# A change to a kernel

A Trainium2 kernel in raw Bass. Each change is traced through the code before it is run; then its result is given, and at the end why.

## The inputs

The reference program's inputs, by name, type and shape:

~~~text
L0_attn_x: float32 [2, 4096, 256]
L0_attn_norm_w: float32 [256]
L0_attn_in_proj_w: float32 [1024, 256]
L0_attn_conv_w: float32 [512, 1, 4]
L0_attn_conv_b: float32 [512]
L0_attn_x_proj_w: float32 [48, 512]
L0_attn_dt_proj_w: float32 [512, 16]
L0_attn_dt_proj_b: float32 [512]
L0_attn_A_log: float32 [512, 16]
L0_attn_D_param: float32 [512]
L0_attn_out_proj_w: float32 [256, 512]
L0_ffn_gate_w: float32 [8, 256]
L0_ffn_w1: float32 [8, 512, 256]
L0_ffn_w2: float32 [8, 256, 512]
L0_ffn_w3: float32 [8, 512, 256]
~~~

## The kernel

This version passes the check below. Parts that the changes do not touch are left out, as marked.

~~~python
from contextlib import ExitStack
import concourse.bass as bass
from concourse import mybir
F32 = mybir.dt.float32
ALU = mybir.AluOpType
ACT = mybir.ActivationFunctionType
AX = mybir.AxisListType
P = 128
LN_EPS = 1e-5
RMS_EPS = 1.1920928955078125e-07
JITTER2 = 0.02
def wait(eng, sem, value):
    if not isinstance(value, int) or value > 0:
        eng.wait_ge(sem, value)
def at_col(table, i):
    return table[:, i:i + 1] if isinstance(i, int) else table[:, bass.ds(i, 1)]
def build(nc, x, norm_w, inT_d, conv_w, conv_b, xpT_d, dtT_d, dt_b, A_log, D_par, outT_d, gwT_d, w1T_d, w2T_d, w3T_d, out):
    BATCH, SEQ, DM = x.shape
    DI = conv_w.shape[0]
    TAPS = conv_w.shape[2]
    NS = A_log.shape[1]
    R = dtT_d.shape[0]
    E = gwT_d.shape[1]
    HID = w1T_d.shape[2]
    T = 256
    NT = T // P
    KD = DM // P
    CH = DI // P
    IC = HID // P
    U = CH * NS // 2
    assert U == 32 and BATCH == 2 and NT == 2
    ROWS = R + 2 * NS
    BIAS_ROW = 64
    HALO = TAPS - 1
    JB = SEQ // T
    RING = 8
# ... lines 37 to 55 stand in the diff
        def sb(name, shape, dt=F32):
            return ctx.enter_context(nc.sbuf_tensor(name, shape, dt))
        def psum(name, shape, dt=F32):
            return ctx.enter_context(nc.psum_tensor(name, shape, dt))
        def sem(name):
            return ctx.enter_context(nc.semaphore(name))
        ROW = DM + 2
        part = TILES * ROW
        W = sb("W", [P, part + 8 * 1024])
        expert = KD * HID
        wt = W[:, 0:WSLOTS * 3 * expert].rearrange("p (r m) -> p r m", r=WSLOTS)
        w1 = wt[:, :, 0:expert].rearrange("p r (k i) -> p r k i", k=KD)
        w3 = wt[:, :, expert:2 * expert].rearrange("p r (k i) -> p r k i", k=KD)
# ... lines 69 to 76 stand in the diff
        xpT = sb("xpT", [P, CH, ROWS])
        dtT = sb("dtT", [BIAS_ROW + 1, DI])
        cb_row = dtT[BIAS_ROW:BIAS_ROW + 1, :]
        KDT = ROWS + 1
        gwT = sb("gwT", [P, KD, E])
        nw = sb("nw", [P, KD])
        cw = sb("cw", [P, CH, TAPS])
        dpar = sb("dpar", [P, CH])
# ... lines 85 to 87 left out
        ident = sb("ident", [P, P])
        mean = scratch[5][:, 512:576]
        vv, yy, aa = [scratch[5][:, at:at + 2 * TILES].rearrange("p (k t) -> p k t", k=2) for at in (576, 704, 832)]
        rstd = yy[:, 0, :]
# ... lines 92 to 95 left out
        nm = sb("nm", [P, TILES])
# ... lines 97 to 120 left out
        xtT = sb("xtT", [P, KD, P])
        ones = xtT[:, 0, :]
# ... lines 123 to 129 stand in the diff
        G = psum("G", [P, 2, HID])
# ... lines 131 to 151 stand in the diff
        lg = scratch[0][:, 0:TILES * E].rearrange("p (t e) -> p t e", e=E)
        lgabs = scratch[0][:, TILES * E:2 * TILES * E].rearrange("p (t e) -> p t e", e=E)
        bnst = scratch[2][:, 0:TILES * 6].rearrange("p (t k) -> p t k", k=6)
# ... lines 155 to 161 stand in the diff
        rows_v = out.rearrange("b (j r) d -> b j r d", r=T)
        out_v = out.rearrange("b (j t p) d -> b j p t d", p=P, t=NT)
        MOMENTS, FINISH, NEWTON = 8, 4, 4
# ... lines 165 to 171 stand in the diff
            for _ in range(k):
                j, b = (j, 0) if b else (j - 1, 1)
                if isinstance(j, int) and j < 0:
# ... lines 175 to 194 left out
        def tiles_at(j, b, v, stage):
            known = isinstance(j, int)
            for k in range(PER):
                at = k * 2 * U // PER + stage
                if at == U * b + v and not (known and (j < J0 or j == JB - 2 and k >= LAST or j == JB - 1)):
                    return (j - J0) * PER + k, k
# ... lines 201 to 230 stand in the diff
        block = ctx.enter_context(nc.Block())
        @block.sync
        def _(sp):
            def load_x(j, b):
                n = number(j, b)
                sp.wait_ge(s_inT, 16)
                if isinstance(n, int) and n < 3:
                    wait(sp, s_xn, 2 * n)
# ... lines 239 to 241 left out
            def reload_x(j, b):
                n = number(j, b)
                sp.wait_ge(s_inT, 16)
# ... lines 245 to 253 left out
            def load_b(j, b, r):
# ... lines 255 to 257 left out
                wait(sp, s_dbu, 32 * n + 4 * (r + 1 - BRING))
                sp.dma_start(bbc[:, r % BRING], b_dram[b][2 * r:2 * r + 2, :].partition_broadcast(P)).then_inc(s_b[r % BRING], 16)
            def store_out(j, b):
                sp.wait_ge(s_res, number(j, b) + 1)
                sp.dma_start(out_v[b, j], res).then_inc(s_mamba, 16)
            def first_weights(g):
                e = sp.value_load(at_col(eid[0:1, :], g), min_val=0, max_val=E - 1)
                for to, src in ((w1, w1T_d), (w3, w3T_d), (w2, w2T_d)):
                    sp.dma_start(to[:, g], src[bass.ds(e, 1)].rearrange("a (k p) i -> p (a k) i", p=P)).then_inc(s_w[g], 16)
            def load_weights(g, r, to, src, free):
                e = sp.value_load(at_col(eid[0:1, :], g), min_val=0, max_val=E - 1)
# ... lines 269 to 281 stand in the diff
                    sp.dma_start(x_all[:, n // 2, n % 2, :, 0:DM], x_v[n % 2, n // 2]).then_inc(s_xall[g], 16)
# ... lines 283 to 288 stand in the diff
            for g in range(3, len(XGROUPS)):
                load_all(g)
            load_x(0, 1)
# ... lines 292 to 311 stand in the diff
                for v in range(32):
                    if v % 4 == 0 and v // 4 + LEAD < 8:
# ... lines 314 to 321 stand in the diff
                        store_out(*prv)
                    if due("result", v - 2) and nxt and after(*nxt):
# ... lines 324 to 338 stand in the diff
            run(sp, step)
            reload_x(JB - 1, 1)
            store_out(JB - 1, 1)
            sp.wait_ge(s_bst, 16 * 2 * JB)
            sp.wait_ge(s_mamba, 16 * 2 * JB)
# ... lines 344 to 370 stand in the diff
                pool.wait_ge(s_mamba, 16 * (n + 1))
                pool.dma_start(rows_v[n % 2, n // 2], moe_dram[n * T:(n + 1) * T, :], accum_op=ALU.add,
                               max_dma_last_dim=4 * 4 * DM).then_inc(s_add, 16)
            def make_dbu(blk, v):
# ... lines 375 to 379 left out
                if q == 0:
                    wait(pool, s_htr, g - RING + 2)
                    wait(pool, s_carry, NS * n + s + 1 - RING // 2)
# ... lines 383 to 389 left out
            def w_minus_1(j, b):
                pool.tensor_scalar(tmpA[:, :, :], tmpB[:, :, :], 1.0, -1.0, ALU.add, ALU.add).then_inc(s_wm, 1)
            def correction(j, b):
                n = number(j, b)
                pool.wait_ge(s_wm, n + 1)
                pool.tensor_tensor(tmpA[:, :, :], tmpB[:, :, :], tmpA[:, :, :], ALU.subtract).then_inc(s_corr, 1)
            def make_delta(j, b):
# ... lines 397 to 399 left out
                pool.tensor_tensor(delta[:, b], delta[:, b], tmpA[:, :, :], ALU.add).then_inc(s_delta, 1)
# ... lines 401 to 404 left out
            pool.memset(ident[:, :], 0.0).then_inc(s_id, 1)
            pool.wait_ge(s_id, 1)
            pool.affine_select(out=ident[:, :], in_=ident[:, :], compare_op=ALU.not_equal, fill=1.0, base=0,
                               pattern=[[-1, P]], channel_multiplier=1).then_inc(s_id, 1)
            pool.memset(ones[:, :], 1.0).then_inc(s_id, 1)
            pool.wait_ge(s_id, 3)
# ... lines 411 to 417 stand in the diff
            pool.wait_ge(s_id, 6)
            pool.memset(one_row, 1.0).then_inc(s_id, 1)
            pool.wait_ge(s_id, 7)
            pool.memset(dtT[0:ROWS, :], 0.0).then_inc(s_id, 1)
# ... lines 422 to 431 stand in the diff
            w_minus_1(0, 0)
            correction(0, 0)
# ... lines 434 to 437 left out
            def step(j, b):
                nxt = after(j, b)
                for v in range(32):
                    if nxt and due("wm", v):
# ... lines 442 to 447 stand in the diff
                        make_dbu(nxt, v + AHEAD - 32)
                    if nxt:
# ... lines 450 to 452 left out
                            correction(*nxt)
                        if due("delta", v):
# ... lines 455 to 465 stand in the diff
            add_result(2 * JB - 1)
        @block.scalar
        def _(act):
            def dispatch_T(i):
# ... lines 470 to 475 stand in the diff
                act.activation(yy[:, :, lo:TILES], vv[:, :, lo:TILES], ACT.Ln).then_inc(s_rs0, 1)
            def first_rsqrt_exp():
                lo = EARLY * NT
                act.wait_ge(s_rs0, 1)
                act.activation(yy[:, :, lo:TILES], yy[:, :, lo:TILES], ACT.Exp, scale=-0.5).then_inc(s_rs0, 1)
# ... lines 481 to 488 stand in the diff
                    act.activation(xr[:, t, :], xraw[:, t, :], ACT.Identity, bias=at_col(nrs, q),
                                   scale=at_col(rs, q)).then_inc(s_xn, 1)
            def residual(j, b):
                n = number(j, b)
                act.wait_ge(s_xres, 16 * (n + 1))
                for t in range(NT):
                    q = NT * n + t
                    act.activation(xraw[:, t, :], xraw[:, t, :], ACT.Identity, bias=at_col(nm, q),
                                   scale=at_col(onep, q)).then_inc(s_oacc, 1)
            def evacuate_rT(j, b):
                n = number(j, b)
                act.wait_ge(s_tr, n + 1)
                wait(act, s_zmm, 2 * (n - 1))
                act.copy(xrT[:, b], FB[:, :, :]).then_inc(s_xT, 1)
            def logits():
                act.wait_ge(s_plg, TILES)
                act.copy(lg[:, :, :], LG).then_inc(s_lg, 1)
                act.activation(lgabs[:, :, :], LG, ACT.Abs).then_inc(s_lg, 1)
            def route_exp():
                act.wait_ge(s_nd, 1)
                act.activation(scratch[3], scratch[3], ACT.Exp, scale=-1.0).then_inc(s_rexp, 1)
            def tile_step(j, b, v):
                if at := tiles_at(j, b, v, XT_COPY):
                    g, k = at
# ... lines 513 to 523 stand in the diff
                    g, k = at
# ... lines 525 to 532 stand in the diff
                wait(act, s_sp, 2 * n)
                wait(act, s_halo, 2 * n)
# ... lines 535 to 540 left out
            def copy_xs(j, b, q):
                n = number(j, b)
                act.wait_ge(s_xsmm, 2 * n + q + 1)
                src = FA if q else FB
                act.copy(xs[:, 2 * q:2 * q + 2, HALO:HALO + T], src[:, :, :]).then_inc(s_xs, 1)
            def tanh_u(j, b, q):
                n = number(j, b)
                act.wait_ge(s_conv, 2 * n + q + 1)
                wait(act, s_z, 2 * (n - 1))
                act.activation(tmpB[:, 2 * q:2 * q + 2, :], (FA if q else FB)[:, :, :], ACT.Tanh,
                               scale=0.5).then_inc(s_tu, 1)
# ... lines 552 to 580 left out
            def tanh_z(j, b, q):
# ... lines 582 to 585 left out
                act.activation(tmpB[:, 2 * q:2 * q + 2, :], (FA if q else FB)[:, :, :], ACT.Tanh,
                               scale=0.5).then_inc(s_tz, 1)
            def make_da(blk, v):
# ... lines 589 to 592 left out
                wait(act, s_scan, 32 * n + v - 1)
# ... lines 594 to 601 left out
            def front(j, b):
# ... lines 603 to 609 left out
                copy_xdbc(j, b)
                abs_dt(j, b, 0)
# ... lines 612 to 629 stand in the diff
            act.activation(nega[:, :, :], alog[:, :, :], ACT.Exp).then_inc(s_nega, 1)
            front(0, 0)
            first_rsqrt()
            copy_cT(0, 0)
# ... lines 634 to 639 stand in the diff
                for v in range(32):
                    if v < 31:
# ... lines 642 to 644 left out
                    if v % 2 == 0:
# ... lines 646 to 651 stand in the diff
                        if v == LOGITS:
                            logits()
                        if v == ROUTE:
# ... lines 655 to 690 left out
        def _(dve):
# ... lines 692 to 715 left out
            def refine(lo, hi):
                to = slice(lo, hi)
                dve.wait_ge(s_rs0, 2)
# ... lines 719 to 722 left out
            def tables(lo, hi):
                to = slice(lo, hi)
                chain(dve.tensor_copy(rs[:, to], yy[:, 1, to]))
                chain(dve.scalar_tensor_tensor(out=nm[:, to], in0=mean[:, to], scalar=-1.0, in1=yy[:, 0, to],
                                               op0=ALU.mult, op1=ALU.mult))
# ... lines 728 to 737 stand in the diff
                done += 1
                ins.then_inc(s_route, 1)
                dve.wait_ge(s_route, done)
            def four(i):
                return scratch[i].rearrange("p (w t e) -> p w t e", w=2, e=E)
            def route():
# ... lines 744 to 747 left out
                diff, diffc, equal, keep, onehot, tmp = (four(i) for i in (2, 3, 4, 5, 6, 7))
                link(dve.memset(starts, 1.0))
                link(dve.memset(sv[:, :, 0:1], 0.0))
                dve.wait_ge(s_lg, 2)
# ... lines 752 to 758 left out
                dve.tensor_scalar(scratch[3], scratch[2], 0.0, None, ALU.max).then_inc(s_nd, 1)
# ... lines 760 to 771 left out
                link(dve.scalar_tensor_tensor(out=scratch[6][:, 512:1024], in0=count, scalar=1.0,
                                              in1=scratch[4][:, 512:1024], op0=ALU.is_equal, op1=ALU.mult))
                dve.wait_ge(s_rexp, 1)
                link(dve.tensor_tensor(scratch[7], scratch[3], scratch[5], ALU.mult))
                total = scratch[3][:, 0:2 * TILES]
                link(dve.tensor_reduce(total, scratch[7].rearrange("p (q e) -> p q e", e=E), AX.X, ALU.add))
# ... lines 778 to 784 stand in the diff
                for w in range(2):
                    link(dve.tensor_copy(bye[:, :, w, :], oh[:, w].rearrange("p t e -> p e t")))
                starts = scratch[7]
                link(dve.memset(starts, 1.0))
                link(dve.memset(starts.rearrange("p (e q) -> p e q", e=E)[:, :, 0:1], 0.0))
# ... lines 790 to 793 left out
                dve.wait_ge(s_route, done)
                dve.tensor_copy(small[:, 1, :], small[:, 0, :]).then_inc(s_tot, 1)
                dve.wait_ge(s_cnt, 1)
# ... lines 797 to 801 left out
                link(dve.tensor_tensor(small[:, 6, :], small[:, 5, :], small[:, 4, :], ALU.subtract))
                link(dve.scalar_tensor_tensor(out=small[:, 7, :], in0=small[:, 6, :], scalar=float(P),
                                              in1=small[:, 2, :], op0=ALU.mult, op1=ALU.add))
                add = small[:, 7, :].unsqueeze(2).to_broadcast([P, E, 2 * TILES])
                link(dve.tensor_tensor(rank_e, rank_e, add, ALU.add))
# ... lines 807 to 822 stand in the diff
                    dve.wait_ge(s_th, g + 1)
                    dve.scalar_tensor_tensor(out=ha[:, :], in0=ha[:, :], scalar=1.0, in1=G[:, 0, :],
                                             op0=ALU.add, op1=ALU.mult).then_inc(s_a2, 1)
            def tile_ha(j, b, v):
                if at := tiles_at(j, b, v, MULT):
                    g, k = at
                    dve.wait_ge(s_h3, g + 1)
                    dve.wait_ge(s_a2, g + 1)
                    dve.tensor_tensor(ha[:, :], ha[:, :], G[:, 1, :], ALU.mult).then_inc(s_ha, 1)
            def silu_u(j, b, q):
                n = number(j, b)
                dve.wait_ge(s_tu, 2 * n + q + 1)
                wait(dve, s_ymm, 2 * (n - 1))
                dve.scalar_tensor_tensor(out=u2[:, b, 2 * q:2 * q + 2, :], in0=tmpB[:, 2 * q:2 * q + 2, :], scalar=1.0,
                                         in1=(FA if q else FB)[:, :, :], op0=ALU.add, op1=ALU.mult).then_inc(s_u, 1)
            def relu_ln(j, b, q):
                n = number(j, b)
                dve.wait_ge(s_ln, n + 1)
                dve.scalar_tensor_tensor(out=delta[:, b, 2 * q:2 * q + 2, :], in0=(FA if q else FB)[:, :, :], scalar=0.0,
                                         in1=lnw[:, 2 * q:2 * q + 2, :], op0=ALU.max, op1=ALU.add).then_inc(s_sp, 1)
# ... lines 843 to 865 left out
            def silu_z(j, b, q):
                n = number(j, b)
                dve.wait_ge(s_tz, 2 * n + q + 1)
                wait(dve, s_omm, NT * n)
                dve.scalar_tensor_tensor(out=zs[:, 2 * q:2 * q + 2, :], in0=tmpB[:, 2 * q:2 * q + 2, :], scalar=1.0,
                                         in1=(FA if q else FB)[:, :, :], op0=ALU.add, op1=ALU.mult).then_inc(s_z, 1)
# ... lines 872 to 877 left out
            def result(j, b):
# ... lines 879 to 881 left out
                wait(dve, s_mamba, 16 * n)
                dve.tensor_tensor(res, FA[:, :, :], xraw[:, :, :], ALU.add).then_inc(s_res, 1)
            stats(0)
# ... lines 885 to 895 stand in the diff
                              ALU.mult).then_inc(s_prep, 1)
            for at, to, by in ((0, R, 0.5), (R, R + NS, 0.25), (R + NS, ROWS, 0.5)):
                dve.tensor_scalar(xpT[:, :, at:to], xpT[:, :, at:to], by, None, ALU.mult).then_inc(s_prep, 1)
            dve.wait_ge(s_nega, 1)
            dve.tensor_scalar(nega[:, :, :], nega[:, :, :], -1.0, None, ALU.mult).then_inc(s_prep, 1)
            dve.tensor_scalar(hdpar[:, :], dpar[:, :], 0.5, None, ALU.mult).then_inc(s_prep, 1)
            dve.wait_ge(s_prep, KD + 6)
            dve.tensor_tensor(dskip[:, :, :], ident[:, :].unsqueeze(1).to_broadcast([P, CH, P]),
                              hdpar[:, :].unsqueeze(2).to_broadcast([P, CH, P]), ALU.mult).then_inc(s_prep, 1)
            dve.wait_ge(s_outT, 16)
# ... lines 906 to 913 left out
            moments(EARLY * NT, TILES)
            for q in range(2):
# ... lines 916 to 923 stand in the diff
                for v in range(32):
                    scan(j, b, v)
                    if u := lagged(j, b, v, LAG):
# ... lines 927 to 937 stand in the diff
                        if q := due("gate_y", v, 2):
# ... lines 939 to 957 left out
        def _(pe):
# ... lines 959 to 984 left out
            def in_proj(b, q, half):
                dst = FA if q else FB
                for c in range(2):
                    at = half * DI + (2 * q + c) * P
# ... lines 989 to 1010 left out
            def conv(j, b, c):
# ... lines 1012 to 1015 left out
                dst = (FA if q else FB)[:, c % 2, :]
# ... lines 1017 to 1045 left out
            def transpose_h(blk, u):
# ... lines 1047 to 1051 left out
                wait(pe, s_acc, 32 * n + u - 1)
# ... lines 1053 to 1055 left out
            def y_mm(j, b, q):
# ... lines 1057 to 1059 left out
                dst = FA if q else FB
# ... lines 1061 to 1064 left out
                for m in range(2):
                    c = 2 * q + m
                    for k in range(NT):
                        i = pe.matmul(dst[:, m, k * P:(k + 1) * P], yT[:, b, k, c * P:(c + 1) * P], ident[:, :],
                                      start=False, stop=True, skip_group_check=True)
                i.then_inc(s_ymm, 1)
            def count_ranks():
                pe.wait_ge(s_tot, 1)
# ... lines 1073 to 1085 stand in the diff
                    pe.wait_ge(s_xtT, g + 1)
                    pe.wait_ge(s_w[k % WSLOTS], 48 * filled(j, b, v, H1))
                    wait(pe, s_yo, g)
# ... lines 1089 to 1092 left out
                    i.then_inc(s_h1, 1)
                if at := tiles_at(j, b, v, H3):
# ... lines 1095 to 1099 left out
                    i.then_inc(s_h3, 1)
                if at := tiles_at(j, b, v, Y):
                    g, k = at
                    pe.wait_ge(s_ha, g + 1)
# ... lines 1104 to 1106 left out
                    i.then_inc(s_y2, 1)
# ... lines 1108 to 1115 left out
            pe.wait_ge(s_id, 10)
            transpose_x(0, 0)
            pe.wait_ge(s_prep, KD)
# ... lines 1119 to 1124 stand in the diff
            pe.wait_ge(s_prep, KD + 4)
            xproj_mm(0, 0)
# ... lines 1127 to 1130 left out
            def step(j, b):
                nxt = after(j, b)
                prv = before(j, b)
                for v in range(32):
# ... lines 1135 to 1137 left out
                    if 0 <= unit(j, b, v) - 2 < PAIRS:
                        dispatch_logits(unit(j, b, v) - 2)
                    if unit(j, b, v) < PAIRS:
# ... lines 1141 to 1146 stand in the diff
                        if q := due("y", v, 2):
                            y_mm(*prv, q - 1)
# ... lines 1149 to 1205 left out
~~~

## The check

Each version is built for the chip and then run in the instruction-level simulator with its race detector on. The run must end, and the outputs must be finite and agree with the reference within bounds. A version can fail by a data race, a semaphore race, a deadlock, NaN or inf, wrong values, a read of memory that it has not written, or a refusal by the build. The simulator fills memory that was never written with NaN and refuses most reads of bytes that still belong to an earlier tile.

## Change 1, to the kernel above

~~~diff
--- before.py
+++ after.py
@@ -37,19 +37,18 @@
     AHEAD = 3
     LAG = 4
     ZROWS = 2
-    ZSTEP = 2
+    ONEHOTS = 8
     TILES = BATCH * SEQ // P
     SLOTTED = TILES * 2 + E
-    J0 = 3
-    PER = 12
-    WSLOTS = 4
+    J0 = 1
+    PER = 10
+    WSLOTS = 5
     BRING = 4
     LEAD = 2
-    META = 4
+    META = 5
     PAIRS = TILES // NT
     EARLY = 2
-    NPRE = 8
-    LOW_TILES = TILES + TILES // 2
+    NPRE = 2
     NTILES = 2 * TILES + E - 1
     LAST = NTILES - PER * (JB - 2 - J0)
     with ExitStack() as ctx:
@@ -69,8 +68,8 @@
         w2 = wt[:, :, 2 * expert:3 * expert].rearrange("p r (k h) -> p r k h", k=IC)
         xall = W[:, 0:part].rearrange("p (t d) -> p t d", t=TILES)
         late = W[:, WSLOTS * 3 * expert:part]
-        xt = late[:, 0:DM]
-        yo = late[:, DM:3 * DM].rearrange("p (r d) -> p r d", r=2)
+        xt = late[:, 0:2 * ROW].rearrange("p (r d) -> p r d", r=2)
+        yo = late[:, 2 * ROW:2 * ROW + 2 * DM].rearrange("p (r d) -> p r d", r=2)
         scratch = [W[:, part + i * 1024:part + (i + 1) * 1024] for i in range(8)]
         inT = sb("inT", [P, KD, 2 * DI])
         outT = sb("outT", [P, CH, DM])
@@ -123,7 +122,10 @@
         below = xtT[:, 1, :]
         fill = sb("fill", [P, ZROWS * ROW])
         ha = fill[:, 0:HID]
-        meta = sb("meta", [P, META, 2])
+        token = sb("token", [P, META], mybir.dt.uint32)
+        weight = sb("weight", [P, META, 2])
+        tokens = sb("tokens", [P, 2 * TILES], mybir.dt.int32)
+        spare = sb("spare", [P, 1])
         zs = sb("zs", [P, CH, T])
         DA = psum("DA", [P, 2, 2, T])
         HT = psum("HT", [P, NT, DI])
@@ -131,21 +133,22 @@
         FA = psum("FA", [P, 2, T])
         FB = psum("FB", [P, 2, T])
         b_dram = nc.dram_tensor("b_dram", (2, NS, T), F32).ap()
-        xbuf = nc.dram_tensor("xbuf", (SLOTTED * P, ROW), F32).ap()
+        xn_dram = nc.dram_tensor("xn_dram", (TILES * P + P, ROW), F32).ap()
         moe_dram = nc.dram_tensor("moe_dram", (TILES * P + P, DM), F32).ap()
         (s_par, s_prep, s_id, s_x, s_xres, s_xn, s_oacc, s_tr, s_xT, s_xsmm, s_zmm, s_xs, s_halo, s_conv, s_tu,
          s_u, s_xpmm, s_xdbc, s_bst, s_btmm, s_ct, s_dtmm, s_abs, s_et, s_wm, s_ln, s_sp, s_corr, s_delta, s_du,
          s_da, s_dbu, s_scan, s_carry, s_htr, s_acc, s_ymm, s_tz, s_z, s_y, s_omm, s_res,
-         s_mamba, s_zsrc, s_zfill, s_stats, s_rstd, s_nrm, s_inT, s_outT, s_nega, s_rs0, s_ptr, s_pev, s_plg, s_lg, s_nd, s_rexp,
-         s_route, s_tot, s_cnt, s_slot, s_disp, s_xt, s_xtr, s_xtT, s_h1, s_h3, s_th, s_a2, s_ha,
-         s_y2, s_yo, s_sc, s_mz, s_add, s_gate, s_iota, s_disp2) = [sem(n) for n in """
+         s_mamba, s_zsrc, s_xnd, s_stats, s_rstd, s_nrm, s_inT, s_outT, s_nega, s_rs0, s_ptr, s_pev, s_plg, s_lg, s_nd, s_rexp,
+         s_route, s_tot, s_cnt, s_slot, s_oh, s_xtr, s_xtT, s_h1, s_h3, s_th, s_a2, s_ha,
+         s_y2, s_yo, s_sc, s_mz, s_add, s_gate, s_iota, s_inv, s_gt, s_ix, s_idx, s_nw, s_bias) = [sem(n) for n in """
             s_par s_prep s_id s_x s_xres s_xn s_oacc s_tr s_xT s_xsmm s_zmm s_xs s_halo s_conv s_tu
             s_u s_xpmm s_xdbc s_bst s_btmm s_ct s_dtmm s_abs s_et s_wm s_ln s_sp s_corr s_delta s_du
             s_da s_dbu s_scan s_carry s_htr s_acc s_ymm s_tz s_z s_y s_omm s_res
-            s_mamba s_zsrc s_zfill s_stats s_rstd s_nrm s_inT s_outT s_nega s_rs0 s_ptr s_pev s_plg s_lg s_nd s_rexp
-            s_route s_tot s_cnt s_slot s_disp s_xt s_xtr s_xtT s_h1 s_h3 s_th s_a2 s_ha
-            s_y2 s_yo s_sc s_mz s_add s_gate s_iota s_disp2""".split()]
+            s_mamba s_zsrc s_xnd s_stats s_rstd s_nrm s_inT s_outT s_nega s_rs0 s_ptr s_pev s_plg s_lg s_nd s_rexp
+            s_route s_tot s_cnt s_slot s_oh s_xtr s_xtT s_h1 s_h3 s_th s_a2 s_ha
+            s_y2 s_yo s_sc s_mz s_add s_gate s_iota s_inv s_gt s_ix s_idx s_nw s_bias""".split()]
         s_w = [sem(f"s_w{i}") for i in range(WSLOTS)]
+        s_xt = [sem(f"s_xt{i}") for i in range(2)]
         s_b = [sem(f"s_b{i}") for i in range(BRING)]
         XGROUPS = [(0, 2), (2, 4)] + [(n, n + 4) for n in range(4, 2 * JB, 4)]
         s_xall = [sem(f"s_xall{i}") for i in range(len(XGROUPS))]
@@ -155,7 +158,14 @@
         pxT = scratch[6].rearrange("p (k d t) -> p k d t", k=2, d=KD)
         zrow = fill[:, :].rearrange("p (r d) -> p r d", d=ROW)
         gate = scratch[1][:, 0:2 * TILES]
-        slot = scratch[6][:, 512:512 + 2 * TILES].bitcast(mybir.dt.uint32)
+        onehot = W[:, part + 4 * 1024:part + 4 * 1024 + ONEHOTS * (P + SLOTTED)].rearrange("p (r c) -> p r c", r=ONEHOTS)
+        hi, lo, tokv = [scratch[1][:, at:at + 2 * TILES] for at in (128, 256, 384)]
+        hi_i = scratch[1][:, 512:512 + 2 * TILES].bitcast(mybir.dt.int32)
+        slot_i = scratch[1][:, 640:640 + 2 * TILES].bitcast(mybir.dt.int32)
+        its = scratch[2][:, 0:SLOTTED]
+        idxf, index, second_of, first_of = [scratch[0][:, at * SLOTTED:(at + 1) * SLOTTED] for at in range(4)]
+        index = index.bitcast(mybir.dt.uint32)
+        INV = G[:, 1, 0:SLOTTED]
         LG = G[:, 1, :].rearrange("p (t e) -> p t e", e=E)
         PX = G[:, 0, :].rearrange("p (d t) -> p d t", d=KD)
         x_v = x.rearrange("b (j t p) d -> b j p t d", p=P, t=NT)
@@ -165,7 +175,8 @@
         EARLY_DONE = EARLY * NT + MOMENTS + FINISH
         LATE_MOMENTS = EARLY_DONE + (TILES - EARLY * NT) + MOMENTS
         NPREP = KD + 8
-        NPAR = 16 * 9
+        NCLEAR = 16 * (TILES // ZROWS + 2)
+        NPAR = 16 * 6
         def number(j, b):
             return j * 2 + b
         def before(j, b, k=1):
@@ -201,30 +212,30 @@
                 if at - 2 * U == U * b + v and not (known and (j <= J0 or j == JB - 1)):
                     return (j - J0 - 1) * PER + k, k
             return None
-        def filled(j, b, v, stage):
+        def filled(j, b, v, stage, ring=WSLOTS):
             for k in range(PER):
                 at = k * 2 * U // PER + stage
                 if at == U * b + v:
-                    return (j - J0) * (PER // WSLOTS) + k // WSLOTS + 1
+                    return (j - J0) * (PER // ring) + k // ring + 1
                 if at - 2 * U == U * b + v:
-                    return (j - J0 - 1) * (PER // WSLOTS) + k // WSLOTS + 1
-        ADD_FROM = 26
+                    return (j - J0 - 1) * (PER // ring) + k // ring + 1
+        ADD_FROM = 50
         def add_slot(j, b, v):
             at = (j - JB + 2) * 2 * U + U * b + v - ADD_FROM if isinstance(j, int) and j >= JB - 2 else -1
-            return at // 3 if at >= 0 and at % 3 == 0 and at // 3 < 2 * JB - 1 else None
+            return at // 2 if at >= 0 and at % 2 == 0 and at // 2 < 2 * JB - 1 else None
         SLOTS = {"z": 0, "tanh_z": 2, "silu_z": 3, "y": 4, "gate_y": 7, "out": 8, "oacc": 9, "result": 11,
                  "normalise": 5, "transpose": 8, "copy_xT": 10, "xs0": 10, "xs1": 12, "copy_xs0": 12, "copy_xs1": 14,
                  "conv": 13, "tanh_u0": 15, "silu_u0": 16, "tanh_u1": 17, "silu_u1": 18, "x_proj": 18, "copy_xdbc": 20,
                  "dt": 20, "abs": 22, "exp": 24, "ln": 25, "sp": 26, "wm": 26, "corr": 26, "delta": 28, "du": 28,
                  "cT": 28, "copy_cT": 30}
         LOGITS, ROUTE = 2, 3
-        DISPATCH = 8
         def unit(j, b, v):
             return U * number(j, b) + v if isinstance(j, int) else 2 * U * JB
         def second(j, b):
             return isinstance(j, int) and number(j, b) == 1
-        XT, XT_COPY, H1, H3, TANH, A2, MULT, Y, YO, SCATTER = 0, 2, 2, 3, 4, 5, 5, 5, 7, 9
-        W1_LOAD, W3_LOAD, W2_LOAD = 6, 7, 9
+        INDEX, GATHER = 0, 1
+        XT, XT_COPY, H1, H3, TANH, A2, MULT, Y, YO, SCATTER = 5, 7, 7, 8, 9, 10, 10, 10, 12, 14
+        W1_LOAD, W3_LOAD, W2_LOAD = 11, 12, 14
         def due(name, v, parts=1):
             k = v - SLOTS[name]
             return k + 1 if 0 <= k < parts else 0
@@ -269,13 +280,6 @@
                 sp.wait_ge(s_inT, 16)
                 sp.wait_ge(free, g - WSLOTS + 1)
                 sp.dma_start(to[:, r], src[bass.ds(e, 1)].rearrange("a (k p) i -> p (a k) i", p=P)).then_inc(s_w[r], 16)
-            def load_tile(g, r):
-                wait(sp, s_xtr, g)
-                src = xbuf.rearrange("(g p) d -> g p d", p=P)[g]
-                sp.dma_start(xt[:, :], src[:, 0:DM]).then_inc(s_xt, 16)
-                if not isinstance(g, int) or g >= META:
-                    sp.wait_ge(s_sc, 16 * (g - META + 1))
-                sp.dma_start(meta[:, r, :], src[:, DM:ROW]).then_inc(s_xt, 16)
             x_all = xall.rearrange("p (j b t) d -> p j b t d", b=BATCH, t=NT)
             def load_all(g):
                 for n in range(*XGROUPS[g]):
@@ -283,6 +287,11 @@
             sp.dma_start(xraw[:, :, :], x_v[0, 0]).then_inc(s_x, 16)
             load_all(0)
             sp.dma_start(inT[:, :, :], inT_d.rearrange("(k p) n -> p k n", p=P)).then_inc(s_inT, 16)
+            sp.wait_ge(s_id, 10)
+            sp.dma_start(cb_row.rearrange("o (c p) -> o c p", p=P),
+                         conv_b.rearrange("p c -> c p").unsqueeze(0), allow_slow_non_contiguous=True).then_inc(s_bias, 16)
+            sp.dma_start(dtT[ROWS:KDT, :].rearrange("o (c p) -> o c p", p=P),
+                         dt_b.rearrange("p c -> c p").unsqueeze(0), allow_slow_non_contiguous=True).then_inc(s_bias, 16)
             load_all(1)
             load_all(2)
             sp.dma_start(outT[:, :, :], outT_d.rearrange("(c p) n -> p c n", p=P)).then_inc(s_outT, 16)
@@ -292,20 +301,19 @@
             store_b(0, 0)
             for r in range(LEAD):
                 load_b(0, 0, r)
-            zrows = xbuf.rearrange("(g r p) d -> g p r d", p=P, r=ZROWS)
             mrows = moe_dram[0:TILES * P, :].rearrange("(g p r) d -> g p r d", p=P, r=ZROWS)
-            def clear(j, b, v):
-                i = U * number(j, b) + v
-                if i == 0:
-                    sp.wait_ge(s_zsrc, 2)
-                for g in range(ZSTEP * i, ZSTEP * i + ZSTEP):
-                    if g < SLOTTED // ZROWS:
-                        sp.dma_start(zrows[g], zrow).then_inc(s_zfill, 16)
-                g = i - U * 2
-                if 0 <= g < TILES // ZROWS:
-                    sp.dma_start(mrows[g], zrow[:, :, 0:DM]).then_inc(s_mz, 16)
-                if g == TILES // ZROWS:
+            xn_rows = xn_dram[0:TILES * P, :].rearrange("(g t p) d -> g p t d", p=P, t=8)
+            def clear(g):
+                if g == 0:
+                    sp.wait_ge(s_zsrc, 1)
+                    sp.dma_start(xn_dram[TILES * P:TILES * P + P, :], zrow[:, 0, :]).then_inc(s_mz, 16)
+                sp.dma_start(mrows[g], zrow[:, :, 0:DM]).then_inc(s_mz, 16)
+                if g == TILES // ZROWS - 1:
                     sp.dma_start(moe_dram[TILES * P:TILES * P + P, :], zrow[:, 0, 0:DM]).then_inc(s_mz, 16)
+            def store_normalised():
+                sp.wait_ge(s_gate, 2)
+                for g in range(TILES // 8):
+                    sp.dma_start(xn_rows[g], xall[:, 8 * g:8 * g + 8, :]).then_inc(s_xnd, 16)
             def step(j, b):
                 nxt = after(j, b)
                 prv = before(j, b)
@@ -314,8 +322,8 @@
                         load_b(j, b, v // 4 + LEAD)
                     elif v % 4 == 0 and nxt:
                         load_b(*nxt, v // 4 + LEAD - 8)
-                    if isinstance(j, int) and number(j, b) < 4:
-                        clear(j, b, v)
+                    if unit(j, b, v) < TILES // ZROWS:
+                        clear(unit(j, b, v))
                     if v == SLOTS["transpose"] and prv:
                         reload_x(*prv)
                     if due("result", v - 1) and prv:
@@ -324,15 +332,12 @@
                         load_x(*after(*nxt))
                     if due("copy_xdbc", v - 1) and nxt:
                         store_b(*nxt)
-                    if unit(j, b, v) == U * 5 + 12:
-                        sp.wait_ge(s_disp, 16 * LOW_TILES)
-                        sp.wait_ge(s_disp2, 16 * (2 * TILES - LOW_TILES))
-                        sp.wait_ge(s_slot, 2)
-                        load_tile(0, 0)
-                    if (g := unit(j, b, v) - U * 5 - 13) >= 0 and g % 4 == 0 and g // 4 < WSLOTS:
-                        first_weights(g // 4)
-                    if (at := tiles_at(j, b, v, XT + 1)) and not (isinstance(at[0], int) and at[0] == NTILES - 1):
-                        load_tile(at[0] + 1, (at[1] + 1) % META)
+                    if unit(j, b, v) == U + ROUTE + 1:
+                        store_normalised()
+                        sp.wait_ge(s_xnd, 16 * (TILES // 8))
+                        sp.wait_ge(s_slot, 1)
+                        for g in range(WSLOTS):
+                            first_weights(g)
                     for stage, to, src, free in ((W1_LOAD, w1, w1T_d, s_h1), (W3_LOAD, w3, w3T_d, s_h3), (W2_LOAD, w2, w2T_d, s_y2)):
                         if (at := tiles_at(j, b, v, stage)) and not (isinstance(at[0], int) and at[0] + WSLOTS >= NTILES):
                             load_weights(at[0] + WSLOTS, at[1] % WSLOTS, to, src, free)
@@ -344,27 +349,27 @@
             sp.wait_ge(s_add, 16 * 2 * JB)
         @block.gpsimd
         def _(pool):
-            def dispatch(i):
-                if i == 0:
-                    pool.wait_ge(s_slot, 1)
-                    pool.wait_ge(s_zfill, 16 * (SLOTTED // ZROWS))
-                    pool.wait_ge(s_nrm, TILES)
-                if i == TILES:
-                    pool.wait_ge(s_disp, 16 * TILES)
-                    pool.tensor_copy(xall[:, :, DM + 1], gate[:, TILES:2 * TILES]).then_inc(s_gate, 1)
-                    pool.wait_ge(s_gate, 1)
-                pool.indirect_dma_start(xbuf[:, :], bass.IndirectOffsetOnAxis(ap=slot[:, i:i + 1], axis=0),
-                                        xall[:, i % TILES, :], None
-                                        ).then_inc(s_disp if i < LOW_TILES else s_disp2, 16)
+            def choose(g, r):
+                if isinstance(g, int) and g == 0:
+                    pool.wait_ge(s_idx, 1)
+                pool.tensor_copy(token[:, r:r + 1], at_col(index, g)).then_inc(s_ix, 1)
+            def gather_ready(g):
+                pool.wait_ge(s_ix, g + 1)
+                if not isinstance(g, int) or g > 1:
+                    pool.wait_ge(s_xtr, g - 1)
+                    pool.wait_ge(s_gt, 2 * (g - 1))
+            def gather(g, k):
+                if isinstance(g, int) and g == 0:
+                    pool.wait_ge(s_xnd, 16 * (TILES // 8))
+                    pool.wait_ge(s_mz, NCLEAR)
+                pool.indirect_dma_start(xt[:, k % 2, :], None, xn_dram[:, :],
+                                        bass.IndirectOffsetOnAxis(ap=token[:, k % META:k % META + 1], axis=0)).then_inc(s_xt[k % 2], 16)
             def scatter_ready(g):
                 pool.wait_ge(s_yo, g + 1)
                 wait(pool, s_sc, 16 * g)
-            def scatter(g, r):
-                if isinstance(g, int) and g == 0:
-                    pool.wait_ge(s_mz, 16 * (TILES // ZROWS + 1))
-                index = meta[:, r, 0:1].bitcast(mybir.dt.uint32)
-                pool.indirect_dma_start(moe_dram[:, :], bass.IndirectOffsetOnAxis(ap=index, axis=0),
-                                        yo[:, r % 2, :], None, compute_op=ALU.add).then_inc(s_sc, 16)
+            def scatter(g, k):
+                pool.indirect_dma_start(moe_dram[:, :], bass.IndirectOffsetOnAxis(ap=token[:, k % META:k % META + 1], axis=0),
+                                        yo[:, k % 2, :], None, compute_op=ALU.add).then_inc(s_sc, 16)
             def add_result(n):
                 if n == 0:
                     pool.wait_ge(s_sc, 16 * NTILES)
@@ -411,7 +416,7 @@
             pool.affine_select(out=below[:, :], in_=ones[:, :], compare_op=ALU.is_gt, fill=0.0, base=0,
                                pattern=[[1, P]], channel_multiplier=-1).then_inc(s_id, 1)
             pool.iota(eid[:, :], [[1, SLOTTED]], base=0, channel_multiplier=0).then_inc(s_iota, 1)
-            pool.iota(xall[:, :, DM].bitcast(mybir.dt.int32), [[P, TILES]], base=0, channel_multiplier=1).then_inc(s_iota, 1)
+            pool.iota(tokens[:, :], [[TILES * P, 2], [P, TILES]], base=1, channel_multiplier=1).then_inc(s_iota, 1)
             pool.memset(mhalf, -0.5).then_inc(s_id, 1)
             pool.wait_ge(s_id, 5)
             pool.memset(xdbc[32:64, :], 1.0).then_inc(s_id, 1)
@@ -422,10 +427,7 @@
             pool.wait_ge(s_id, 8)
             pool.memset(halo[:, :, :, :], 0.0).then_inc(s_id, 1)
             pool.memset(carry[:, :, :, :], 0.0).then_inc(s_id, 1)
-            spare = zrow[:, :, DM].bitcast(mybir.dt.int32)
             pool.memset(fill[:, :], 0.0).then_inc(s_zsrc, 1)
-            pool.wait_ge(s_zsrc, 1)
-            pool.iota(spare, [[0, ZROWS]], base=TILES * P, channel_multiplier=1).then_inc(s_zsrc, 1)
             pool.wait_ge(s_stats, EARLY * NT + MOMENTS)
             pool.tensor_tensor(yy[:, :, 0:EARLY * NT], vv[:, :, 0:EARLY * NT], mhalf, ALU.pow).then_inc(s_rstd, 1)
             exp_ready(0, 0)
@@ -442,6 +444,8 @@
                         exp_ready(*nxt)
                     if at := tiles_at(j, b, v, SCATTER):
                         scatter_ready(at[0])
+                    if at := tiles_at(j, b, v, GATHER):
+                        gather_ready(at[0])
                     if v + AHEAD < 32:
                         make_dbu((j, b), v + AHEAD)
                     elif nxt:
@@ -455,11 +459,12 @@
                             make_delta(*nxt)
                         if due("du", v):
                             make_du(*nxt)
-                    i = unit(j, b, v) - U - DISPATCH
-                    if 0 <= i < 2 * TILES:
-                        dispatch(i)
+                    if at := tiles_at(j, b, v, GATHER):
+                        gather(at[0], at[1])
+                    if at := tiles_at(j, b, v, INDEX):
+                        choose(at[0], at[1] % META)
                     if at := tiles_at(j, b, v, SCATTER):
-                        scatter(at[0], at[1] % META)
+                        scatter(at[0], at[1])
                     if (i := add_slot(j, b, v)) is not None:
                         add_result(i)
             run(pool, step)
@@ -470,6 +475,10 @@
                 act.wait_ge(s_ptr, i + 1)
                 wait(act, s_plg, NT * (i - 1))
                 act.copy(pxT[:, i % 2], PX).then_inc(s_pev, 1)
+            def normalise_all(i):
+                for q in range(NT * i, NT * i + NT):
+                    act.activation(xall[:, q, 0:DM], xall[:, q, 0:DM], ACT.Identity, bias=at_col(nm, q),
+                                   scale=at_col(rstd, q)).then_inc(s_nrm, 1)
             def first_rsqrt():
                 lo = EARLY * NT
                 act.wait_ge(s_stats, LATE_MOMENTS)
@@ -481,8 +490,6 @@
             def normalise(j, b):
                 n = number(j, b)
                 act.wait_ge(s_x, 16 * (n + 1))
-                if isinstance(n, int) and n == EARLY:
-                    act.wait_ge(s_stats, LATE_MOMENTS + NEWTON + FINISH)
                 wait(act, s_delta, n)
                 for t in range(NT):
                     q = NT * n + t
@@ -513,11 +520,18 @@
                     act.wait_ge(s_xtr, g + 1)
                     wait(act, s_h3, g)
                     act.copy(xtT[:, :, :], G[:, 1, 0:DM].rearrange("p (k t) -> p k t", k=KD)).then_inc(s_xtT, 1)
+                    r = k % META
+                    act.wait_ge(s_idx, 1)
+                    act.activation(weight[:, r, 0:1], xt[:, k % 2, DM + 1:ROW], ACT.Identity,
+                                   scale=at_col(second_of, g)).then_inc(s_gt, 1)
+                    act.wait_ge(s_gt, 2 * g + 1)
+                    act.activation(weight[:, r, 1:2], xt[:, k % 2, DM:DM + 1], ACT.Identity, bias=weight[:, r, 0:1],
+                                   scale=at_col(first_of, g)).then_inc(s_gt, 1)
                 if at := tiles_at(j, b, v, TANH):
                     g, k = at
                     act.wait_ge(s_h1, g + 1)
                     if isinstance(g, int) and g == 0:
-                        act.wait_ge(s_mz, 16 * (TILES // ZROWS + 1))
+                        act.wait_ge(s_mz, NCLEAR)
                     wait(act, s_y2, g)
                     act.activation(ha[:, :], G[:, 0, :], ACT.Tanh, scale=0.5).then_inc(s_th, 1)
                 if at := tiles_at(j, b, v, YO):
@@ -525,8 +539,9 @@
                     act.wait_ge(s_y2, g + 1)
                     if not isinstance(g, int) or g > 1:
                         act.wait_ge(s_sc, 16 * (g - 1))
+                    act.wait_ge(s_gt, 2 * g + 2)
                     act.activation(yo[:, k % 2, :], G[:, 0, 0:DM], ACT.Identity,
-                                   scale=meta[:, k % META, 1:2]).then_inc(s_yo, 1)
+                                   scale=weight[:, k % META, 1:2]).then_inc(s_yo, 1)
             def halo_in(j, b):
                 n = number(j, b)
                 wait(act, s_conv, 2 * n)
@@ -612,18 +627,14 @@
                 abs_dt(j, b, 1)
                 exp_dt(j, b)
                 ln_dt(j, b)
-            for dst, src in ((nw, norm_w), (dpar, D_par)):
-                act.dma_start(dst[:, :], src).then_inc(s_par, 16)
+            act.dma_start(nw[:, :], norm_w).then_inc(s_nw, 16)
             act.dma_start(cw[:, :, :], conv_w.rearrange("(c p) o k -> p c (o k)", p=P)).then_inc(s_par, 16)
             act.dma_start(alog[:, :, :], A_log.rearrange("(c p) s -> p c s", p=P)).then_inc(s_par, 16)
             act.dma_start(xpT[:, :, :], xpT_d.rearrange("(c p) r -> p c r", p=P)).then_inc(s_par, 16)
-            act.dma_start(gwT[:, :, :], gwT_d.rearrange("(k p) e -> p k e", p=P)).then_inc(s_par, 16)
+            act.dma_start(dpar[:, :], D_par).then_inc(s_par, 16)
             act.wait_ge(s_id, 10)
             act.dma_start(dtT[0:R, :], dtT_d).then_inc(s_par, 16)
-            act.dma_start(dtT[ROWS:KDT, :].rearrange("o (c p) -> o c p", p=P),
-                          dt_b.rearrange("p c -> c p").unsqueeze(0), allow_slow_non_contiguous=True).then_inc(s_par, 16)
-            act.dma_start(cb_row.rearrange("o (c p) -> o c p", p=P),
-                          conv_b.rearrange("p c -> c p").unsqueeze(0), allow_slow_non_contiguous=True).then_inc(s_par, 16)
+            act.dma_start(gwT[:, :, :], gwT_d.rearrange("(k p) e -> p k e", p=P)).then_inc(s_par, 16)
             act.wait_ge(s_stats, EARLY_DONE)
             normalise(0, 0)
             act.wait_ge(s_par, NPAR)
@@ -634,6 +645,9 @@
             first_rsqrt_exp()
             act.wait_ge(s_prep, NPREP)
             make_da((0, 0), 0)
+            act.wait_ge(s_stats, LATE_MOMENTS + NEWTON + FINISH)
+            for i in range(NPRE):
+                normalise_all(i)
             def step(j, b):
                 nxt = after(j, b)
                 prv = before(j, b)
@@ -646,6 +660,8 @@
                         if u := lagged(j, b, v // 2, 1, NS):
                             keep_carry(*u)
                     tile_step(j, b, v)
+                    if unit(j, b, v) + NPRE < PAIRS:
+                        normalise_all(unit(j, b, v) + NPRE)
                     if 0 <= unit(j, b, v) - 1 < PAIRS:
                         dispatch_T(unit(j, b, v) - 1)
                     if second(j, b):
@@ -728,10 +744,6 @@
                 chain(dve.scalar_tensor_tensor(out=nrs[:, to], in0=mean[:, to], scalar=-1.0, in1=yy[:, 1, to],
                                                op0=ALU.mult, op1=ALU.mult))
                 chain(dve.tensor_scalar(onep[:, to], yy[:, 0, to], 1.0, None, ALU.add))
-            def normalise_all(i):
-                for q in range(NT * i, NT * i + NT):
-                    dve.tensor_scalar(xall[:, q, 0:DM], xall[:, q, 0:DM], at_col(mean, q), at_col(rstd, q),
-                                      ALU.subtract, ALU.mult).then_inc(s_nrm, 1)
             done = 0
             def link(ins):
                 nonlocal done
@@ -778,7 +790,9 @@
                 twice = scratch[3][:, 2 * TILES:4 * TILES]
                 link(dve.tensor_scalar(twice, total, 2.0, None, ALU.mult))
                 link(dve.reciprocal(gate[:, :], twice))
-                link(dve.tensor_copy(xall[:, :, DM + 1], gate[:, 0:TILES]))
+                for w in range(2):
+                    dve.wait_ge(s_route, done)
+                    dve.tensor_copy(xall[:, :, DM + w], gate[:, w * TILES:(w + 1) * TILES]).then_inc(s_gate, 1)
             def place():
                 bye = scratch[4].rearrange("p (e w t) -> p e w t", e=E, w=2)
                 oh = four(6)
@@ -807,16 +821,36 @@
                 link(dve.scalar_tensor_tensor(out=rank, in0=rank, scalar=-1.0, in1=scratch[4], op0=ALU.add, op1=ALU.mult))
                 where = scratch[3][:, 0:2 * TILES]
                 link(dve.tensor_reduce(where, rank.rearrange("p (e q) -> p q e", e=E), AX.X, ALU.add))
-                dve.tensor_copy(slot[:, :], where).then_inc(s_slot, 1)
-                its = scratch[2][:, 0:SLOTTED]
+                link(dve.tensor_copy(slot_i, where))
+                link(dve.tensor_single_scalar(hi_i, slot_i, 7, ALU.logical_shift_right))
+                link(dve.tensor_copy(hi, hi_i))
+                link(dve.scalar_tensor_tensor(out=lo, in0=hi, scalar=-float(P), in1=where, op0=ALU.mult, op1=ALU.add))
                 dve.wait_ge(s_iota, 2)
                 cmp = W[:, part + 5 * 1024:part + 5 * 1024 + SLOTTED * E].rearrange("p (i e) -> p i e", e=E)
+                link(dve.tensor_copy(tokv, tokens[:, :]))
                 link(dve.tensor_copy(its, eid[:, :]))
                 link(dve.tensor_tensor(cmp, its.unsqueeze(2).to_broadcast([P, SLOTTED, E]),
                                        small[:, 5, :].unsqueeze(1).to_broadcast([P, SLOTTED, E]), ALU.is_ge))
                 link(dve.tensor_reduce(scratch[3][:, 0:SLOTTED], cmp, AX.X, ALU.add))
-                dve.wait_ge(s_slot, 1)
                 dve.tensor_scalar(eid[:, :], scratch[3][:, 0:SLOTTED], float(E - 1), None, ALU.min).then_inc(s_slot, 1)
+            def invert():
+                for q in range(2 * TILES):
+                    wait(dve, s_inv, q - ONEHOTS + 1)
+                    dve.tensor_scalar(onehot[:, q % ONEHOTS, 0:P], its[:, 0:P], lo[:, q:q + 1], None,
+                                      ALU.is_equal).then_inc(s_oh, 1)
+                    dve.tensor_scalar(onehot[:, q % ONEHOTS, P:P + SLOTTED], its, hi[:, q:q + 1], tokv[:, q:q + 1],
+                                      ALU.is_equal, ALU.mult).then_inc(s_oh, 1)
+                dve.wait_ge(s_inv, 2 * TILES)
+                absent = scratch[3][:, 0:SLOTTED]
+                link(dve.tensor_scalar(absent, INV, 0.0, None, ALU.is_equal))
+                link(dve.tensor_scalar(second_of, INV, TILES * P + 0.5, None, ALU.is_ge))
+                link(dve.tensor_scalar(first_of, second_of, -1.0, 1.0, ALU.mult, ALU.add))
+                link(dve.scalar_tensor_tensor(out=idxf, in0=second_of, scalar=-float(TILES * P), in1=INV,
+                                              op0=ALU.mult, op1=ALU.add))
+                link(dve.tensor_scalar(spare[:, :], tokv[:, 0:1], float(TILES * P), None, ALU.add))
+                link(dve.scalar_tensor_tensor(out=idxf, in0=absent, scalar=spare[:, 0:1], in1=idxf,
+                                              op0=ALU.mult, op1=ALU.add))
+                dve.tensor_scalar(index, idxf, -1.0, None, ALU.add).then_inc(s_idx, 1)
             def tile_a2(j, b, v):
                 if at := tiles_at(j, b, v, A2):
                     g, k = at
@@ -885,11 +919,12 @@
             moments(0, EARLY * NT)
             dve.wait_ge(s_rstd, 1)
             tables(0, EARLY * NT)
-            dve.wait_ge(s_par, NPAR)
+            dve.wait_ge(s_nw, 16)
             dve.wait_ge(s_inT, 16)
             for k in range(KD):
                 dve.tensor_scalar(inT[:, k, :], inT[:, k, :], nw[:, k:k + 1], None, ALU.mult).then_inc(s_prep, 1)
             dve.wait_ge(s_id, 10)
+            dve.wait_ge(s_par, NPAR)
             dve.tensor_tensor(cwd[:, :, :, :].rearrange("p c k i -> p (c k) i"),
                               ident[:, :].unsqueeze(1).to_broadcast([P, CH * TAPS, P]),
                               cw[:, :, :].rearrange("p c k -> p (c k)").unsqueeze(2).to_broadcast([P, CH * TAPS, P]),
@@ -916,8 +951,6 @@
                 relu_ln(0, 0, q)
             refine(EARLY * NT, TILES)
             tables(EARLY * NT, TILES)
-            for i in range(NPRE):
-                normalise_all(i)
             def step(j, b):
                 nxt = after(j, b)
                 prv = before(j, b)
@@ -927,11 +960,10 @@
                         add_state(*u)
                     tile_a2(j, b, v)
                     tile_ha(j, b, v)
-                    if unit(j, b, v) + NPRE < PAIRS:
-                        normalise_all(unit(j, b, v) + NPRE)
                     if second(j, b) and v == ROUTE:
                         route()
                         place()
+                        invert()
                     if prv:
                         if q := due("silu_z", v, 2):
                             silu_z(*prv, q - 1)
@@ -1073,13 +1105,18 @@
                 pe.wait_ge(s_lg, 2)
                 pe.matmul(G[:, 0, 0:E], below[:, :], small[:, 1, :], start=True, stop=True)
                 pe.matmul(G[:, 0, E:2 * E], ones[:, :], small[:, 1, :], start=True, stop=True).then_inc(s_cnt, 1)
+            def invert():
+                for q in range(2 * TILES):
+                    pe.wait_ge(s_oh, 2 * q + 2)
+                    pe.matmul(INV, onehot[:, q % ONEHOTS, 0:P], onehot[:, q % ONEHOTS, P:P + SLOTTED],
+                              start=(q == 0), stop=(q == 2 * TILES - 1)).then_inc(s_inv, 1)
             def tile_step(j, b, v):
                 if at := tiles_at(j, b, v, XT):
                     g, k = at
-                    pe.wait_ge(s_xt, 32 * (g + 1))
+                    pe.wait_ge(s_xt[k % 2], 16 * filled(j, b, v, XT, 2))
                     wait(pe, s_ha, g)
                     for c in range(KD):
-                        i = pe.transpose(G[:, 1, c * P:(c + 1) * P], xt[:, c * P:(c + 1) * P], ident[:, :])
+                        i = pe.transpose(G[:, 1, c * P:(c + 1) * P], xt[:, k % 2, c * P:(c + 1) * P], ident[:, :])
                     i.then_inc(s_xtr, 1)
                 if at := tiles_at(j, b, v, H1):
                     g, k = at
@@ -1119,6 +1156,7 @@
             xs_mm(0, 0, 0)
             xs_mm(0, 0, 1)
             pe.wait_ge(s_par, NPAR)
+            pe.wait_ge(s_bias, 32)
             pe.wait_ge(s_prep, KD + 1)
             for c in range(CH):
                 conv(0, 0, c)
@@ -1141,6 +1179,7 @@
                         dispatch_T(unit(j, b, v))
                     if second(j, b) and v == ROUTE:
                         count_ranks()
+                        invert()
                     if prv:
                         if q := due("z", v, 2):
                             z_mm(*prv, q - 1)
~~~

### Trace

1. Hunks in order.
- Constants: J0 3→1, PER 12→10, WSLOTS 4→5, META 4→5, NPRE 2, ONEHOTS 8.
- `late`: `xt` gets two slots, `yo` moves.
- `meta` goes; `token`, `weight`, `tokens`, `spare` arrive.
- DRAM `xbuf` becomes `xn_dram`. Semaphores are renamed; `s_xt` becomes a pair.
- Scratch views `onehot`, `hi`, `lo`, `tokv`, `its`, `idxf`, `index`; PSUM view `INV`.
- `NCLEAR`, `NPAR`; `filled` gets a ring; ADD_FROM and all stages move.
- sync: bias loads, new `clear`, `store_normalised`, earlier weights; `load_tile` goes.
- gpsimd: dispatch scatter is replaced by `choose` and `gather`; iotas change.
- scalar: `normalise_all`, gate selection into `weight`, parameter DMAs reordered.
- vector: gate copies, hi/lo split, `invert`; wait on `s_nw`.
- tensor: `invert`, `s_xt[k % 2]`, wait on `s_bias`.

2. Shapes. `PX` splits HID into KD times 256, one 512-float bank, so HID=512 and KD=2 fit, giving DM=256. `mean` is 64 wide, so TILES=64; `LG` then gives E=8. ROW=258, JB=16, SLOTTED=136, NTILES=135, LAST=135-10*13=5. Part is 64*258=16512 floats; five weight slots take 5*3*1024=15360; 1152 remain. `xt` takes 516 and `yo` 512, ending at 1028. They fit. New SBUF bytes per partition are 20+40+512+4 less 32, about 544; the full total cannot be formed from the printed lines.

3. Does the tile schedule cover each tile once? Starts are 0,6,12,19,25,32,38,44,51,57. Blocks j=1..13 give 130, j=14 gives k<5, total 135. The last stage there is 25+14=39, so nothing wraps into j=15. PER divides by 5 and by 2, so ring slots remain k-static. For j=1,k=0 `filled(...,2)` gives 1; j=2,k=9 gives 5+4+1=10; tile 134 (j=14,k=4) gives 65+2+1=68, and even tiles 0..134 number 68. The body of `run` is left out; dynamic blocks at j>=2 have g>=8 in the wrapped branch, so the integer-only special cases at g of 0 and 1 lie in j=1.

4. Parameter loads. `s_par` now gets cw, alog, xpT, dpar, dtT, gwT: six, matching `NPAR = 16 * 6`. `nw` is guarded by `dve.wait_ge(s_nw, 16)`. Both bias rows total 32, and `pe.wait_ge(s_bias, 32)` stands before `conv`. Could sync's `s_id` 10 wait stall startup? Pool reaches ten increments before its first `s_stats` wait, so it cannot close a loop. The printed preparation ops number KD+8 with dskip and outT, leaving none for dtT.

5. `normalise_all` on ScalarE computes rstd*x + nm, with nm=-mean*yy[:,0]; that equals the old formula. It needs `nm` and `rstd` of every tile: `act.wait_ge(s_stats, LATE_MOMENTS + NEWTON + FINISH)` precedes it. VectorE reaches the end of `tables` after `s_rs0` 2, which ScalarE supplies in `first_rsqrt_exp` earlier. No cycle. The removed n==EARLY wait is subsumed. At unit u pair u+2 is normalised before `dispatch_T(u-1)` is awaited; the last is pair 31 at unit 29. Do later overwrites of rstd in scratch[5] race? Normalise to transposes to logits to `s_lg` 2 comes before route's overwrites; PE's wait on `s_nrm` is left out.

6. Clears. `clear` runs for units 0..31: 32 moe writes, one for the xn pad, one for the moe pad, 34 in all; NCLEAR=16*34. Pool's gather 0 and ScalarE's first tanh over `fill` both wait for it. The scatter inherits the wait by Pool order. Each count is a full total, as the Trainium skill's page "DMA: Bandwidth & Descriptors" asks.

7. Store and weights. `s_gate` 2 follows both gate columns; the 8 stores cover xall's 64 tiles. `sp.wait_ge(s_xnd, 16 * 8)` comes before `first_weights` overwrites xall. Gather 0 waits the same count before writing the tail region. `eid` is ready at `s_slot` 1. Sync blocks at unit 36 while VectorE routes at unit 35, with B rows already loaded ahead. No cycle is seen.

8. Slot arithmetic. slot=hi*128+lo, by shift 7 on int32 and hi*-128+where. The operands are legal integer views and each op is linked before its reader. Scratch[1] uses 128..768 beside gate; where `small` lives is left out. It survives `cmp`, which ends at 6208 past part. `onehot` spans 4096..6208, ending on the same float, after linked reads of scratch[4] and `cmp`. Could `hi_i`, at 512, hit live data? The route lines that use scratch[1] are left out; gate, hi, lo and tokv are disjoint.

9. Inversion. q=0: two writes, `s_oh` 2, PE waits 2, start=True. q=8 rewrites slot 0 after `s_inv` 1. q=127 waits `s_inv` 120; PE waits 256 and stops. VectorE reads INV only after `s_inv` 128. The whole loop is one accumulation group in G bank 1, where LG was read before `s_lg` 2; the Trainium skill's "PSUM — Partial Sum Buffer" warns of a second group's first_mm and of two engines in one bank, and neither occurs. The final ops have at most one PSUM input each. PE and VectorE reach `invert` after `s_cnt`, so neither waits on the other out of order.

10. Values. Tokens are w*8192+128t+p+1, at most 16384, exact in fp32. The 8192.5 threshold separates w=1 (from 8193) from w=0 (to 8192). Absent gives 0+(p+1+8192)-1 = 8192+p, inside 8320 rows and zero-filled. The indices of a tile are unique, since a token's two experts differ and pads go by partition. That meets the DMA page's warning on duplicates.

11. Token ring. `choose(g)` at stage 0, gather at 1 waiting `s_ix` g+1. Slot reuse by g+5 comes about 32 units later; the scatter of g is at 14, and `scatter_ready(g+1)` near 20 waits `s_sc` 16(g+1). Closed before the rewrite. Every g+5 follows that wait in Pool order.

12. xt ring. Gather g rewrites g-2's slot: it waits `s_xtr` g-1 and `s_gt` 2(g-1), covering PE and both ScalarE gate reads. g=2 waits 1 and 2. These producers sit at stages 5 and 7 of g-2, at least five units earlier, so Pool does not stall the tile it needs. At one v, `GATHER` of 3 (20) and `SCATTER` of 1 (20) coincide; both ready calls precede both issues, with earlier producers. Each `s_xt[i]` has one DMA in flight before its wait.

13. Weight. The first op's result is read as bias after `s_gt` 2g+1, as the same-engine hazard requires. YO waits 2g+2. `second_of` is guarded by `s_idx` 1. The column DM carries w=0, DM+1 w=1, matched to first_of and second_of.

14. Tile stages keep their offsets: XT(g+1) at 11 follows MULT 10, H1(g+1) at 13 follows YO 12. `xtT` still holds ones/below until after `count_ranks`, by PE order through `s_xtr`.

15. Final adds. n=0 at unit 50 of the last two blocks, after the last scatter at 39. n=30 at 110, i.e. b=1 v=14; its store is issued at v=12. `add_result(31)` stays at the tail. The count 0..30 is complete.

16. Weighing. No printed line leads to a failure. The riskiest access is the gather into `xt` over xall's tail and two live slots, closed by `s_xnd`, `s_xtr` and `s_gt`. Remaining doubt lies in hidden uses of scratch[1], the SBUF total and the peeling in `run`. The forecast is a pass.

Verdict before the run: it passes the check (chance of passing: 75 in 100).

### Result

The version passed the check.

## Why change 1 passed

A near version failed with a data race:

~~~text
RaceCondition: Single-core race (core 0)
WRITE(W) without proper synchronization with prior op READ(W) that updates s_sc to 96, but this WRITE only waited on s_sc >= 80. The prior op is SDMA packets on SWDGE queue 0 (qPoolDynamic) engines 0,1,2,3,4,5,6,7,8,9,10,11,12,13,14,15 (#13 on engine 0).
Prior Instruction I-2018 :  PL DMACopy out=[dt.float32@moe_dram_set:[[256, 8320], [1, 256]]] in=[dt.float32@W_set+15876:[[24704, 128], [1, 256]], dt.uint32@token_set:[[5, 128], [1, 1]], R[Pool_last_index_2016]] queue=qPoolDynamic mode=Copy oob_is_err=True cce_op=AluOpType.add single_packet=False ant_dge_precooked=False  update:S[s_sc]+=16
[cut]
~~~

From that version to this one:

~~~diff
--- before.py
+++ after.py
@@ -368,7 +368,7 @@
                 pool.wait_ge(s_yo, g + 1)
                 wait(pool, s_sc, 16 * g)
-            def scatter(g, r):
-                pool.indirect_dma_start(moe_dram[:, :], bass.IndirectOffsetOnAxis(ap=token[:, r:r + 1], axis=0),
-                                        yo[:, r % 2, :], None, compute_op=ALU.add).then_inc(s_sc, 16)
+            def scatter(g, k):
+                pool.indirect_dma_start(moe_dram[:, :], bass.IndirectOffsetOnAxis(ap=token[:, k % META:k % META + 1], axis=0),
+                                        yo[:, k % 2, :], None, compute_op=ALU.add).then_inc(s_sc, 16)
             def add_result(n):
                 if n == 0:
@@ -465,5 +465,5 @@
                         choose(at[0], at[1] % META)
                     if at := tiles_at(j, b, v, SCATTER):
-                        scatter(at[0], at[1] % META)
+                        scatter(at[0], at[1])
                     if (i := add_slot(j, b, v)) is not None:
                         add_result(i)
~~~

The place that breaks most easily is the parity of `yo`. ScalarE writes `yo[:, k % 2, :]`, and the scatter must read the same half. The passing version hands the scatter the raw k: `scatter(at[0], at[1])` reads `yo[:, k % 2, :]` and reduces separately for the index, `token[:, k % META:k % META + 1]`.

The near version passed `at[1] % META` and read `yo[:, r % 2, :]`. With META = 5, k = 5 gives r = 0, so tile 5 is scattered from half 0 although its result lies in half 1. The message fits: the source is `W_set+15876`, which is 5*3*1024 + 2*258 = 15876, half 0, and the scatter raises s_sc to 96, so it is g = 5. The racing write is likely tile 6's ScalarE write of half 0. Its guard `act.wait_ge(s_sc, 16 * (g - 1))` gives 80, enough only for tile 4's scatter, the previous rightful reader of that half.

The rule comes from the code: waiting for the scatter of g-2 is enough only if reader and writer use the same parity. In the kernel before the change META was 4, an even number, so `r % 2` equalled `k % 2`. In the near version tile 5 would also have scattered tile 4's rows; the message reports only the race, so those values are not shown.

The trace in hindsight. The forecast was right, but the decisive risk was not tested. Steps 11 and 12 close the token and `xt` rings, step 13 orders the `weight` writes before their reads, and step 2 only fits `yo` in space. No step compares the half that the scatter reads with the half ScalarE writes, nor notes that META turned odd. Step 16 names the gather as the riskiest access; the near run points to `yo`.

Steps 3, 4, 5 and 8 rest partly on left-out lines (`run`, the outT preparation op, PE's wait on `s_nrm`, route's use of scratch[1]), and step 2 leaves the SBUF total open. The pass settles the space and shows no race or wrong value from those places in the simulator; it settles nothing about a chip.

To carry over. When a ring's length changes from even to odd, recheck every index derived from the reduced counter: `(k % META) % 2` equals `k % 2` for every k only while META is even. Compare the slot that the reader takes with the one that the writer fills at the first wrap.
